# A change to a kernel

A Trainium2 kernel in raw Bass. Each change is traced through the code before it is run; then its result is given, and at the end why.

## The inputs

From the reference program:

~~~python
kernel_name = 'mk_xattn_ffn_d1_seqx_r4_87dd29'
~~~

The reference program's inputs, by name, type and shape:

~~~text
x: float32 [4, 512, 512]
ctx_1024: float32 [4, 512, 256]
L0_xattn_in_proj_w: float32 [512, 256]
L0_xattn_conv_w: float32 [512, 4]
L0_xattn_conv_b: float32 [512]
L0_xattn_x_proj_w: float32 [48, 512]
L0_xattn_dt_proj_w: float32 [512, 16]
L0_xattn_dt_proj_b: float32 [512]
L0_xattn_A_log: float32 [512, 16]
L0_xattn_D: float32 [512]
L0_ffn_w_gate: float32 [2048, 512]
L0_ffn_w_up: float32 [2048, 512]
L0_ffn_w_down: float32 [512, 2048]
L0_ffn_ln_weight: float32 [2048]
~~~

## The kernel

This version passes the check below. Parts that the changes do not touch are left out, as marked.

~~~python
from contextlib import ExitStack
import concourse.bass as bass
from concourse import mybir
F32 = mybir.dt.float32
BF16 = mybir.dt.bfloat16
ALU = mybir.AluOpType
ACT = mybir.ActivationFunctionType
AX = mybir.AxisListType
P = 128
NB, L, E = 4, 512, 512
DM, DS, DR, TAPS = 256, 16, 16, 4
KE = E // P
KL = L // P
KM = DM // P
INNER = 2048
KI = INNER // P
NJ = INNER // 512
TILES = NB * KL
B_AT, C_AT, XD = 32, 48, 64
LN_EPS, Q_EPS, RMS_EPS = 1e-5, 1e-5, 1e-6
MAGIC = 1.5 * 2.0 ** 23
WELEMS = float(INNER * E)
class Steps:
    def __init__(self, eng, sem, started):
        self.eng, self.sem, self.started, self.base, self.n = eng, sem, started, 0, 0
    def done(self, ins):
        ins.then_inc(self.sem, 1)
        self.n += 1
    def wait(self):
        value = self.base + self.n
        value = value if isinstance(value, int) else self.eng.compute_val(value)
        self.eng.wait_ge(self.started, 1)
        self.eng.wait_ge(self.sem, value)
    def enter(self, i, each):
        self.start, self.base, self.n, self.each = self.base + self.n, self.base + self.n + i * each, 0, each
# ... lines 36 to 41 stand in the diff
        def sb(name, shape, dt=F32):
            return es.enter_context(nc.sbuf_tensor(name, shape, dt))
        def sem(name):
            return es.enter_context(nc.semaphore(name))
        arena = sb("arena", [P, 200 * 256])
        def part(at, kib):
# ... lines 48 to 53 stand in the diff
        dt_s = part(117, 2)
        xdbl = part(144, 2)
        dt_lo = part(146, 2)
        corr_s = part(120, 8)
        e_s = part(128, 8)
# ... lines 59 to 63 left out
        dA = part(96, 16).rearrange("p (s k l) -> p s k l", s=2, k=KE)
        dB = part(112, 16).rearrange("p (s k e) -> p s k e", s=2, k=KL)
        hs = part(128, 16).rearrange("p (s k l) -> p s k l", s=2, k=KE)
        ps_ = part(144, 16).rearrange("p (s k l) -> p s k l", s=2, k=KE)
        c_bc = part(160, 4).rearrange("p (s l) -> p s l", s=2)
# ... lines 69 to 88 stand in the diff
        diag_d = sb("diag_d", [P, KE, P])
        bT = sb("bT", [P, NB, KL, DS])
        a_neg = sb("a_neg", [P, KE, DS])
        cw = sb("cw", [P, KE, TAPS])
# ... lines 93 to 109 stand in the diff
            in_proj_done tap0_done conv_steps u_ready xdbl_psum xdbl_ready dt_lo_ready xT_psum bT_ready
# ... lines 111 to 119 stand in the diff
        out_stored = [sem("out_stored0"), sem("out_stored1")]
# ... lines 121 to 129 stand in the diff
        @block.sync
        def _(sp):
            def load(dst, src, s):
                sp.dma_start(dst, src).then_inc(S[s], 16)
            load(in_s, in_t.rearrange("(k p) n -> p k n", p=P), "ctx_loaded")
            load(ctx, ctx_t.rearrange("(k p) n -> p k n", p=P), "ctx_loaded")
            load(cw[:], conv_w.rearrange("(k p) n -> p k n", p=P), "consts_loaded")
# ... lines 137 to 140 left out
            sp.wait_ge(S["started"], 1)
# ... lines 142 to 146 left out
            def store_c(b):
                sp.wait_ge(S["xdbl_ready"], b + 1)
                sp.dma_start(c_dram[b, :, :], xdbl[C_AT:XD, :]).then_inc(S["c_stored"], 16)
            def load_weight(w):
                for k in range(4):
                    sp.dma_start(wt[:, k, :], w_all[w * 4 + k, :, :]).then_inc(w_loaded[k], 16)
            load_weight(0)
            def store_weight(w, more):
                for k in range(4):
                    if more:
                        hold(sp, "w_cut", w * 4 + k + 5)
                        sp.dma_start(wt[:, k, :], w_all[w * 4 + k + 4, :, :]).then_inc(w_loaded[k], 16)
                    hold(sp, "w_staged", w * 4 + k + 1)
                    sp.dma_start(wq_dram[w * 4 + k, :, :], wq_stage[:, k, :]).then_inc(wq_stored[k], 16)
            store_c(0)
            with sp.Fori(0, 2) as w:
                store_c(w + 1)
# ... lines 164 to 170 stand in the diff
            def load_c(b):
                with sp.Fori(0, DS // 2) as j:
                    for s in range(2):
                        sp.wait_ge(S["p_ready"], b * (2 * DS) + j * 4 + 2 * s + 6)
                        sp.dma_start(c_bc[:, s, :], c_dram[b, j * 2 + s, :].partition_broadcast(P)
# ... lines 176 to 181 stand in the diff
            load_w(part(0, 16).bitcast(BF16).rearrange("p (k n) -> p k n", k=4), 0, "wg_loaded")
            load_c(2)
            sp.wait_ge(S["y_kept"], 2)
            load_w(part(16, 16).bitcast(BF16).rearrange("p (k n) -> p k n", k=4), 4, "wu_loaded")
            load_c(3)
# ... lines 187 to 213 stand in the diff
            pool.sem_inc(out_stored[0], 16)
            pool.sem_inc(out_stored[1], 16)
            own.done(nc.gpsimd.memset(ident[:], 0.0))
            own.wait()
            nc.gpsimd.affine_select(out=ident[:], in_=ident[:], compare_op=ALU.not_equal, fill=1.0, base=0,
                                    pattern=[[-1, P]], channel_multiplier=1).then_inc(S["consts_set"], 1)
            nc.gpsimd.memset(mhalf[:], -0.5).then_inc(S["consts_set"], 1)
            def one_plus_e(b):
                hold(pool, "exp_ready", b + 1)
                nc.gpsimd.tensor_scalar(w_s, e_s, 1.0, 1.0, ALU.mult, ALU.add).then_inc(S["w_ready"], 1)
            def delta_du(b):
                hold(pool, "sum_ready", b + 2)
                nc.gpsimd.tensor_tensor(delta_u[:, b, 0, :, :].rearrange("p k l -> p (k l)"),
                                        delta_u[:, b, 0, :, :].rearrange("p k l -> p (k l)"), corr_s,
                                        ALU.subtract).then_inc(S["delta_ready"], 1)
                hold(pool, "delta_ready", b + 1,
                     "duT_psum", b + 1)
                nc.gpsimd.tensor_tensor(du_s, delta_u[:, b, 0, :, :], delta_u[:, b, 1, :, :],
                                        ALU.mult).then_inc(S["du_ready"], 1)
# ... lines 233 to 237 left out
            with pool.Fori(0, NB) as b:
                with pool.Fori(0, DS // 2) as j:
                    for s in range(2):
                        k = b * DS + j * 2 + s
                        pool.wait_ge(c_loaded[s], (b * (DS // 2) + j + 1) * 16)
                        hold(pool, "y_added", k + 1)
                        for half in range(2):
                            hold(pool, "scan_done", k * 4 + 2 * half + 2 + PRIME)
# ... lines 246 to 288 stand in the diff
                for g in range(2):
                    b = p * 2 + g
                    for k in range(KE):
                        hold(act, "in_proj_done", b * KE + k + 1)
                        nc.scalar.activation(delta_u[:, b, 1, k, :], ps[:, 4 * g + k, :], ACT.Identity,
                                             bias=cb[:, k:k + 1],
                                             scale=cw[:, k, TAPS - 1:TAPS]).then_inc(S["tap0_done"], 1)
                for g in range(2):
# ... lines 297 to 299 left out
                    nc.scalar.activation(u, u, ACT.Silu).then_inc(S["u_ready"], 1)
# ... lines 301 to 303 left out
            def sum_weight(w):
                for k in (2, 3):
                    hold(act, w_loaded[k], w * 16 + 16, "w_summed_act", w * 2 + k - 1)
                    nc.scalar.activation(w_junk, wt[:, k, :], ACT.Abs,
                                         accum_out=wstat[:, bass.ds(w * 4 + k, 1)]).then_inc(S["w_summed_act"], 1)
            def softplus(b):
                hold(act, "xdbl_psum", b + 1,
                     "c_stored", b * 16 + 16)
                nc.scalar.activation(xdbl[0:XD, :], ps[0:XD, 4, :], ACT.Copy).then_inc(S["xdbl_ready"], 1)
                hold(act, "xT_psum", b + 1)
                nc.scalar.activation(bT[:, b, :, :],
                                     ps[:, 5, 0:KL * XD].rearrange("p (k n) -> p k n", k=KL)[:, :, B_AT:C_AT],
                                     ACT.Copy).then_inc(S["bT_ready"], 1)
# ... lines 317 to 319 left out
                own.wait()
                nc.scalar.activation(e_s, e_s, ACT.Exp, scale=-1.0).then_inc(S["exp_ready"], 1)
# ... lines 322 to 325 left out
            def scale_weight(w):
                for k in range(4):
                    hold(act, "w_inv_ready", w + 1)
                    nc.scalar.activation(wt[:, k, :], wt[:, k, :], ACT.Identity, bias=magic[:],
                                         scale=winv[:, bass.ds(w, 1)]).then_inc(S["w_scaled"], 1)
            def keep_duT(b):
                hold(act, "duT_psum", b + 2)
                nc.scalar.activation(turned[:, b, :, :], ps[:, 4:8, :], ACT.Copy).then_inc(S["duT_ready"], 1)
# ... lines 334 to 347 left out
            with act.Fori(0, NB) as b:
                with act.Fori(0, DS // 2) as j:
                    for s in range(2):
                        k = b * DS + j * 2 + s
                        hold(act, "dBu_ready", k * 4 + 4)
                        for i in range(KL):
                            nc.scalar.activation(dB[:, s, i, :], turned[:, b, i, :], ACT.Copy,
                                                 scale=bT[:, b, i, bass.ds(j * 2 + s, 1)]).then_inc(S["dB_ready"], 1)
                        for i in range(KE):
# ... lines 357 to 411 stand in the diff
            def step(ins):
                own.done(ins)
                own.wait()
            dve.sem_inc(S["scan_done"], PRIME)
            dve.sem_inc(S["w_mean_done"], 1)
            dve.sem_inc(S["w_cut"], 4)
            dve.sem_inc(S["sum_ready"], 1)
            dve.sem_inc(S["corr_ready"], 1)
# ... lines 420 to 425 stand in the diff
            step(nc.vector.memset(magic[:], MAGIC))
            step(nc.vector.memset(dt_lo[0:32, :], 1.0))
            dve.wait_ge(S["consts_loaded"], 16 * 8)
            dve.wait_ge(S["consts_set"], 2)
            step(nc.vector.tensor_copy(identb[:], ident[:]))
            for k in range(KE):
                own.done(nc.vector.tensor_scalar(diag_d[:, k, :], ident[:], dsk[:, k:k + 1], None, ALU.mult))
            own.wait()
            nc.vector.memset(wstat[:], 0.0).then_inc(S["dve_consts"], 1)
            def conv(b, g):
                v = delta_u[:, b, 1, :, :]
                for i in range(1, TAPS):
                    for k in range(KE):
# ... lines 439 to 442 left out
                        nc.vector.scalar_tensor_tensor(
                            out=v[:, k, i:], in0=ps[:, 4 * g + k, 0:L - i], scalar=cw[:, k, TAPS - 1 - i:TAPS - i],
                            in1=v[:, k, i:], op0=ALU.mult, op1=ALU.add).then_inc(S["conv_steps"], 1)
# ... lines 446 to 448 left out
            def softplus(b):
# ... lines 450 to 452 left out
                nc.vector.scalar_tensor_tensor(out=corr_s, in0=w_s, scalar=1.0, in1=e_s, op0=ALU.subtract,
                                               op1=ALU.subtract).then_inc(S["corr_ready"], 1)
                dve.wait_ge(S["ln_ready"], b + 1)
                d = delta_u[:, b, 0, :, :].rearrange("p k l -> p (k l)")
                nc.vector.scalar_tensor_tensor(out=d, in0=ps[:, 0:4, :].rearrange("p k l -> p (k l)"), scalar=0.0,
                                               in1=d, op0=ALU.max, op1=ALU.add).then_inc(S["sum_ready"], 1)
            def sum_weight(w):
                for k in (0, 1):
                    dve.wait_ge(w_loaded[k], w * 16 + 16)
                    nc.vector.tensor_reduce(out=wstat[:, bass.ds(w * 4 + k, 1)], in_=wt[:, k, :], axis=AX.X,
                                            op=ALU.add, apply_absolute_value=True).then_inc(S["w_summed"], 1)
            def mean_weight(w):
# ... lines 465 to 469 left out
                nc.vector.reciprocal(winv[:, bass.ds(w, 1)], m).then_inc(S["w_inv_ready"], 1)
# ... lines 471 to 483 left out
            nc.vector.tensor_scalar(a_neg[:], a_neg[:], -1.0, None, ALU.mult).then_inc(S["a_ready"], 1)
# ... lines 485 to 492 left out
            def scan(b, j, s):
                k = b * DS + j * 2 + s
                dve.wait_ge(S["p_ready"], k * 2 + 6)
                for i in range(KE):
                    dve.wait_ge(S["dA_ready"], k * 4 + i + 1)
                    dve.wait_ge(S["dBu_ready"], k * 4 + i + 1 + PRIME)
                    nc.vector.tensor_tensor_scan(out=hs[:, s, i, :], data0=dA[:, s, i, :], data1=ps[:, 4 + i, :],
                                                 initial=0.0, op0=ALU.mult, op1=ALU.add).then_inc(S["scan_done"], 1)
            def keep_y(b):
                dve.wait_ge(S["y_added"], b * DS + DS + 2)
                nc.vector.tensor_copy(turned[:, b, :, :], ps[:, 0:4, :]).then_inc(S["y_kept"], 1)
# ... lines 504 to 508 left out
            with dve.Fori(1, NB) as b:
                scan(b, 0, 0)
                scan(b, 0, 1)
                keep_y(b - 1)
                with dve.Fori(1, DS // 2) as j:
# ... lines 514 to 617 stand in the diff
                for k in range(KE):
                    for c in range(KM):
                        last = mm(ps[:, 4 * g + k, :], in_s[:, c, k * P:(k + 1) * P], ctx[:, c, bass.ds(b * L, L)],
                                  start=(c == 0), stop=(c == KM - 1))
                    last.then_inc(S["in_proj_done"], 1)
            def project(b):
                pe.wait_ge(S["u_ready"], b + 1)
                pe.wait_ge(S["duT_ready"], b + 1 if isinstance(b, int) and b == 0 else b)
                for k in range(KE):
                    last = mm(ps[0:XD, 4, :], xp_s[:, k, :], delta_u[:, b, 1, k, :], start=(k == 0),
                              stop=(k == KE - 1))
                last.then_inc(S["xdbl_psum"], 1)
                hold(pe, "xdbl_ready", b + 1)
                for k in range(KL):
                    last = nc.tensor.transpose(ps[:, 5, k * XD:(k + 1) * XD], xdbl[0:XD, k * P:(k + 1) * P],
                                               ident[0:XD, 0:XD])
                last.then_inc(S["xT_psum"], 1)
                pe.wait_ge(S["dt_lo_ready"], b + 1)
                pe.wait_ge(S["sum_ready"], b + 1)
                for k in range(KE):
                    last = mm(ps[:, k, :], dt_s[0:DR + 1, k * P:(k + 1) * P], dt_lo[0:DR + 1, :], start=True,
                              stop=True)
                last.then_inc(S["v_psum"], 1)
            def turn_du(b):
                pe.wait_ge(S["du_ready"], b + 1)
                pe.wait_ge(S["w_mean_done"], b + 1 if not isinstance(b, int) else b)
                for i in range(KL):
                    for k in range(KE):
                        last = nc.tensor.transpose(ps[:, 4 + i, k * P:(k + 1) * P], du_s[:, k, i * P:(i + 1) * P],
                                                   ident[:])
                last.then_inc(S["duT_psum"], 1)
# ... lines 649 to 653 left out
            pe.wait_ge(S["conv_steps"], (NB + 2) * (KE * 3))
            project(0)
            with pe.Fori(0, NB - 1) as b:
# ... lines 657 to 662 left out
                for k in range(4):
                    last = mm(ps[:, 6, 0:1], ones[:], wstat[:, bass.ds(b * 4 + k, 1)], start=(k == 0), stop=(k == 3))
                last.then_inc(S["w_total"], 1)
            pe.wait_ge(S["w_mean_done"], NB)
            turn_du(NB - 1)
            def turn(k, s, i):
                pe.wait_ge(S["dB_ready"], k * 4 + 4)
                pe.wait_ge(S["scan_done"], k * 4 + i + 1 + PRIME - 4)
                for c in range(KL):
                    last = nc.tensor.transpose(ps[:, 4 + i, c * P:(c + 1) * P], dB[:, s, c, i * P:(i + 1) * P],
                                               ident[:])
                last.then_inc(S["dBu_ready"], 1)
            def add(k, s, i, stop):
                pe.wait_ge(S["p_ready"], k * 2 + i // 2 + 1 + PRIME)
                last = mm(ps[:, i, :], ident[:], ps_[:, s, i, :], start=False, stop=stop)
                if i == KE - 1:
                    last.then_inc(S["y_added"], 1)
            def batch(b, first, last_batch):
                if not first:
                    pe.wait_ge(S["y_kept"], b)
# ... lines 683 to 689 left out
                for s in range(2):
                    for i in range(KE):
                        if not last_batch:
                            turn(b * DS + DS + s, s, i)
                        add(b * DS + DS - 2 + s, s, i, s == 1)
            for s in range(2):
                for i in range(KE):
                    turn(s, s, i)
            batch(0, True, False)
# ... lines 699 to 763 stand in the diff
    from concourse.bass_utils import run_bass_kernel_spmd
    g = {k: np.asarray(v) for k, v in inputs.items()}
    w_down = g["L0_ffn_w_down"].T.reshape(4, 4, P, E).transpose(0, 2, 1, 3).reshape(4, P, INNER)
    arrays = {
        "x": g["x"],
        "ctx_t": g["ctx_1024"].reshape(NB * L, DM).T,
# ... lines 770 to 787 left out
~~~

## The check

Each version is built for the chip and then run in the instruction-level simulator with its race detector on. The run must end, and the outputs must be finite and agree with the reference within bounds. A version can fail by a data race, a semaphore race, a deadlock, NaN or inf, wrong values, a read of memory that it has not written, or a refusal by the build. The simulator fills memory that was never written with NaN and refuses most reads of bytes that still belong to an earlier tile. The race detector takes semaphore waits and drains, with what follows from them, as order. Queue order serves between TensorE's matmuls and transposes, except in the row-tile case below; on another engine it does not order a compute instruction's write after an earlier compute instruction's read, whatever the distance. It also counts as data races, when nothing orders them, two engines on one PSUM bank and 32-partition quadrant, reads included; two matmuls from different row tiles of one tiling mode into one bank and quadrant; and two Pool instructions in which different Q7 cores both read or both write the same 16 partitions, the cores being counted from each operand's start partition. A wait on an engine's compute instruction covers its earlier compute instructions. Most reads of SBUF or PSUM bytes last written under another tensor's name are refused, padding included.

## Change 1, to the kernel above

~~~diff
--- before.py
+++ after.py
@@ -36,6 +36,8 @@
     def leave(self, times):
         assert self.n == self.each, f"{self.n} steps in the loop's body"
         self.base, self.n = self.start + times * self.each, 0
+def tile(n):
+    return 0 <= n < TILES
 def mixer_ffn(nc, x, ctx_t, in_t, conv_w, conv_b, xp_t, dt_t, dt_b, a_log, d_skip, w_all, ln_w, out):
     es = ExitStack()
     with es:
@@ -48,6 +50,7 @@
             return arena[:, at * 256:(at + kib) * 256]
         delta_u = part(0, 64).rearrange("p (b w k l) -> p b w k l", b=NB, w=2, k=KE)
         turned = part(64, 32).rearrange("p (b k e) -> p b k e", b=NB, k=KL)
+        y_rows = part(64, 32).rearrange("p (t l) -> p t l", t=TILES)
         ctx = part(96, 16).rearrange("p (k n) -> p k n", k=KM)
         xp_s = part(112, 1).rearrange("p (k n) -> p k n", k=KE)
         in_s = part(113, 4).rearrange("p (k n) -> p k n", k=KM)
@@ -69,20 +72,18 @@
         wg = part(0, 16).bitcast(BF16).rearrange("p (k n) -> p k n", k=4)
         wu = part(16, 16).bitcast(BF16).rearrange("p (k n) -> p k n", k=4)
         wd = part(32, 16).bitcast(BF16).rearrange("p (k n) -> p k n", k=KI)
-        q1T = part(48, 16).bitcast(BF16).rearrange("p (b k n) -> p b k n", b=NB, k=KE)
-        xt = part(96, 8).rearrange("p (k n) -> p k n", k=4)
-        zh = part(104, 8).rearrange("p (k n) -> p k n", k=4)
-        tt = part(112, 8).rearrange("p (k n) -> p k n", k=4)
-        yg = part(120, 8).rearrange("p (k n) -> p k n", k=4)
-        q1 = part(192, 4).bitcast(BF16).rearrange("p (k n) -> p k n", k=4)
+        q1T = part(48, 16).bitcast(BF16).rearrange("p (t k n) -> p t k n", t=TILES, k=KE)
+        x_all = part(168, 32).rearrange("p (t n) -> p t n", t=TILES)
+        lnw = part(96, 8)
+        q2T = part(104, 8).bitcast(BF16).rearrange("p (s k n) -> p s k n", s=2, k=KI)
+        sg = part(112, 4).rearrange("p (s n) -> p s n", s=2)
+        o_s = part(116, 4).rearrange("p (s n) -> p s n", s=2)
+        sq_out = part(120, 4).bitcast(BF16)
+        sz = part(124, 2)
+        xn = part(126, 2)
         h2 = part(128, 16).rearrange("p (s n) -> p s n", s=2)
         p2 = part(144, 16).rearrange("p (s n) -> p s n", s=2)
         q2 = part(160, 8).bitcast(BF16).rearrange("p (s n) -> p s n", s=2)
-        lnw = part(168, 8)
-        q2T = part(176, 8).bitcast(BF16).rearrange("p (s k n) -> p s k n", s=2, k=KI)
-        sg = part(184, 4).rearrange("p (s n) -> p s n", s=2)
-        o_s = part(188, 4).rearrange("p (s n) -> p s n", s=2)
-        sq_out = part(196, 4).bitcast(BF16)
         ident = sb("ident", [P, P])
         identb = sb("identb", [P, P], BF16)
         ones = sb("ones", [P, P])
@@ -93,17 +94,22 @@
         cb = sb("cb", [P, KE])
         dsk = sb("dsk", [P, KE])
         magic = sb("magic", [P, 1])
-        mhalf = sb("mhalf", [P, 4])
+        mhalf = sb("mhalf", [P, 3])
+        q1 = sb("q1", [P, E], BF16)
         wstat = sb("wstat", [P, 3 * 4])
         wmean = sb("wmean", [P, 3])
         winv = sb("winv", [P, 3])
-        bst = sb("bst", [P, 4, 6])
-        mv = sb("mv", [P, 4, 2])
-        var_e, rstd, scl, bia, am4, s4 = [sb(n, [P, 4]) for n in ("var_e", "rstd", "scl", "bia", "am4", "s4")]
-        gsc, usc, ssq, amax, msq, rms, crm, mx, aq, dsc = [
-            sb(n, [P, TILES]) for n in ("gsc", "usc", "ssq", "amax", "msq", "rms", "crm", "mx", "aq", "dsc")]
+        bst = sb("bst", [P, 2, 6])
+        mv = sb("mv", [P, 2, 2])
+        var3, rstd3 = sb("var3", [P, 3]), sb("rstd3", [P, 3])
+        bia = sb("bia", [P, 2])
+        am = sb("am", [P, 1])
+        s1 = sb("s1", [P, 1])
+        scales = sb("scales", [P, TILES, 2])
+        ssq, amax, crm, mx, aq, dsc = [sb(n, [P, TILES]) for n in ("ssq", "amax", "crm", "mx", "aq", "dsc")]
         ps = es.enter_context(nc.psum_tensor("ps", [P, 8, 512], F32))
         ps_q = ps[:, 6:8, :].rearrange("p a n -> p (a n)").bitcast(BF16).rearrange("p (k n) -> p k n", k=KI)
+        ps_q1 = ps[:, 5, 0:256].bitcast(BF16).rearrange("p (k n) -> p k n", k=KE)
         c_dram = nc.dram_tensor("c_rows", [NB, DS, L], F32).ap()
         wq_dram = nc.dram_tensor("w_ternary", [12, P, INNER], BF16).ap()
         names = """consts_loaded ctx_loaded started consts_set act_consts dve_consts
@@ -111,9 +117,9 @@
             v_psum exp_ready w_ready ln_ready corr_ready sum_ready delta_ready du_ready duT_psum duT_ready c_stored
             w_summed w_summed_act w_total w_mean_done w_inv_ready w_scaled w_cut w_staged a_ready
             dA_ready dB_ready dBu_ready scan_done p_ready y_added y_kept
-            lnw_loaded wg_loaded wu_loaded wd_loaded x_loaded var_ready rstd_ready zh_ready zt_ready sz_ready yg_ready
-            yT_psum x1_ready xn_ready q1_ready q1T_psum q1T_ready bias_ready bias2_ready
-            g_psum u_psum sg_ready h_ready ssq_ready p2_ready msq_ready rms_ready aq_ready tq_ready q_ready
+lnw_loaded wg_loaded wu_loaded wd_loaded x_loaded var_ready rstd_ready bias_ready sz_ready yg_ready
+            yT_psum x1_ready xn_ready q1_ready q1T_psum q1T_ready
+            g_psum u_psum sg_ready h_ready ssq_ready p2_ready aq_ready tq_ready q_ready
             qT_psum qT_ready down_psum fin_done dve_steps act_steps pool_steps""".split()
         S = {n: sem(n) for n in names}
         c_loaded = [sem("c_loaded0"), sem("c_loaded1")]
@@ -121,9 +127,11 @@
         w_loaded = [sem(f"w_loaded{k}") for k in range(4)]
         wq_stored = [sem(f"wq_stored{k}") for k in range(4)]
         PRIME = 8
+        STEPS = range(-2, TILES + 2)
         def hold(eng, *waits):
             values = [v if isinstance(v, int) else eng.compute_val(v) for v in waits[1::2]]
-            eng.wait_ge(S["started"], 1)
+            if not all(isinstance(v, int) for v in values):
+                eng.wait_ge(S["started"], 1)
             for name, v in zip(waits[0::2], values):
                 eng.wait_ge(S[name] if isinstance(name, str) else name, v)
         block = es.enter_context(nc.Block())
@@ -164,7 +172,6 @@
                 store_weight(w, True)
             store_c(3)
             store_weight(2, False)
-            load(lnw, ln_w.partition_broadcast(P), "lnw_loaded")
             sp.wait_ge(S["c_stored"], 16 * 5)
             for s in range(4):
                 sp.wait_ge(wq_stored[s], 16 * 3 + 16)
@@ -176,6 +183,9 @@
                                      ).then_inc(c_loaded[s], 16)
             def load_w(dst, first, s):
                 load(dst, wq_dram[first:first + 4, :, :].rearrange("k p n -> p k n"), s)
+            x_v = x.rearrange("b (k p) n -> p (b k) n", p=P)
+            out_v = out.rearrange("b (k p) n -> p (b k) n", p=P)
+            load(x_all, x_v, "x_loaded")
             load_c(0)
             load_c(1)
             sp.wait_ge(S["y_kept"], 1)
@@ -187,27 +197,20 @@
             sp.wait_ge(S["y_kept"], 3)
             load_w(part(32, 16).bitcast(BF16).rearrange("p (k n) -> p k n", k=4), 8, "wd_loaded")
             sp.wait_ge(S["y_kept"], 4)
-            x_v = x.rearrange("b (k p) n -> p b k n", p=P)
-            out_v = out.rearrange("b (k p) n -> p (b k) n", p=P)
-            def load_x(b):
-                load(xt, x_v[:, b, :, :], "x_loaded")
+            load(lnw, ln_w.partition_broadcast(P), "lnw_loaded")
             def store_out(t, s):
                 sp.wait_ge(S["fin_done"], t + 2)
                 sp.dma_start(out_v[:, t, :], o_s[:, s, :]).then_inc(out_stored[s], 16)
-            load_x(0)
-            with sp.Fori(0, NB - 1) as b:
-                sp.wait_ge(S["x1_ready"], b + 1)
-                load_x(b + 1)
-                for i in range(4):
-                    store_out(b * 4 + i, i % 2)
-            for t in range(TILES - 4, TILES):
-                store_out(t, t % 2)
+            with sp.Fori(0, TILES // 2) as i:
+                for s in range(2):
+                    store_out(i * 2 + s, s)
             for s in range(2):
                 sp.wait_ge(out_stored[s], 16 * (TILES // 2) + 16)
         @block.gpsimd
         def _(pool):
             own = Steps(pool, S["pool_steps"], S["started"])
             pool.sem_inc(S["p_ready"], PRIME)
+            pool.sem_inc(S["yg_ready"], 1)
             for k in range(4):
                 pool.sem_inc(wq_stored[k], 16)
             pool.sem_inc(S["c_stored"], 16)
@@ -246,43 +249,36 @@
                             nc.gpsimd.tensor_tensor(
                                 ps_[:, s, 2 * half:2 * half + 2, :], hs[:, s, 2 * half:2 * half + 2, :],
                                 c_bc[:, s:s + 1, :].to_broadcast([P, 2, L]), ALU.mult).then_inc(S["p_ready"], 1)
-            def power(i, dst, src):
-                nc.gpsimd.tensor_tensor(dst, src, mhalf[:, 0:src.shape[1]], ALU.pow).then_inc(S["rstd_ready"], 1)
-            def gate(b):
-                hold(pool, "var_ready", b * 2 + 1)
-                power(0, rstd[:], var_e[:])
-                hold(pool, "sz_ready", b * 4 + 4)
-                nc.gpsimd.tensor_tensor(yg, turned[:, b, :, :], tt, ALU.mult).then_inc(S["yg_ready"], 1)
-            def norm2(b):
-                hold(pool, "var_ready", b * 2 + 2)
-                power(1, rstd[:], var_e[:])
-            def tile(t, s, chain):
-                if chain:
-                    hold(pool, "msq_ready", t)
-                    nc.gpsimd.tensor_tensor(rms[:, bass.ds(t - 1, 1)], msq[:, bass.ds(t - 1, 1)], mhalf[:, 0:1],
-                                            ALU.pow).then_inc(S["rms_ready"], 1)
-                if s is not None:
-                    hold(pool, "h_ready", t * 4 + 6, "q_ready", t + 1)
-                    nc.gpsimd.tensor_tensor(p2[:, s, :], h2[:, s, :], lnw, ALU.mult).then_inc(S["p2_ready"], 1)
+            def power(n, first, last):
+                hold(pool, "var_ready", n)
+                nc.gpsimd.tensor_tensor(rstd3[:, first:last], var3[:, first:last], mhalf[:, first:last],
+                                        ALU.pow).then_inc(S["rstd_ready"], 1)
+            def gate(g):
+                hold(pool, "sz_ready", g + 1)
+                nc.gpsimd.tensor_tensor(y_rows[:, g, :], y_rows[:, g, :], sz, ALU.mult).then_inc(S["yg_ready"], 1)
+            def weigh(t, s, half):
+                hold(pool, "h_ready", t * 4 + 2 * half + 4, "q_ready", t + 1)
+                w = slice(half * 1024, half * 1024 + 1024)
+                nc.gpsimd.tensor_tensor(p2[:, s, w], h2[:, s, w], lnw[:, w], ALU.mult).then_inc(S["p2_ready"], 1)
+            with pool.Fori(0, 5) as g:
+                power(g + 1, 1, 2)
+                gate(g)
             hold(pool, "lnw_loaded", 16)
-            gate(0)
-            norm2(0)
-            tile(0, 0, False)
-            tile(1, 1, True)
-            with pool.Fori(0, NB - 1) as b:
-                gate(b + 1)
-                tile(b * 4 + 2, 0, True)
-                norm2(b + 1)
-                tile(b * 4 + 3, 1, True)
-                tile(b * 4 + 4, 0, True)
-                tile(b * 4 + 5, 1, True)
-            tile(14, 0, True)
-            tile(15, 1, True)
-            tile(16, None, True)
+            for t in STEPS:
+                if tile(t - 1) or tile(t + 2):
+                    power(t + 8, 0 if tile(t + 2) else 2, 3 if tile(t - 1) else 2)
+                if tile(t):
+                    weigh(t, t % 2, 0)
+                if tile(t + 7):
+                    gate(t + 7)
+                if tile(t):
+                    weigh(t, t % 2, 1)
         @block.scalar
         def _(act):
             own = Steps(act, S["act_steps"], S["started"])
             act.sem_inc(S["duT_ready"], 1)
+            act.sem_inc(S["q1T_ready"], 2)
+            act.sem_inc(S["ssq_ready"], 1)
             act.sem_inc(S["w_summed_act"], 1)
             act.wait_ge(S["consts_loaded"], 16 * 8)
             def conv(p):
@@ -357,55 +353,42 @@
                             hold(act, "scan_done", k * 4 + i + 1)
                             nc.scalar.activation(dA[:, s, i, :], delta_u[:, b, 0, i, :], ACT.Exp,
                                                  scale=a_neg[:, i, bass.ds(j * 2 + s, 1)]).then_inc(S["dA_ready"], 1)
-            def gate(b):
-                hold(act, "bias_ready", b + 1)
-                for i in range(4):
-                    nc.scalar.activation(tt[:, i, :], xt[:, i, :], ACT.Silu, bias=bia[:, i:i + 1],
-                                         scale=rstd[:, i:i + 1]).then_inc(S["sz_ready"], 1)
-            def norm2(b):
-                hold(act, "bias2_ready", b + 1)
-                for i in range(4):
-                    nc.scalar.activation(zh[:, i, :], turned[:, b, i, :], ACT.Identity, bias=bia[:, i:i + 1],
-                                         scale=rstd[:, i:i + 1]).then_inc(S["xn_ready"], 1)
-            def keep_q1(b):
-                hold(act, "q1T_psum", b + 1)
-                nc.scalar.activation(q1T[:, b, :, :], ps_q.rearrange("p k n -> p (k n)").rearrange(
-                    "p (k n) -> p k n", k=KE), ACT.Copy).then_inc(S["q1T_ready"], 1)
-            def tile(t, s, chain, turn):
+            def gate(n, g):
+                hold(act, "bias_ready", n, "yg_ready", g + 1)
+                nc.scalar.activation(sz, x_all[:, g, :], ACT.Silu, bias=bia[:, 1:2],
+                                     scale=rstd3[:, 1:2]).then_inc(S["sz_ready"], 1)
+            def norm(n, t):
+                hold(act, "bias_ready", n, "q1_ready", t + 1)
+                nc.scalar.activation(xn, x_all[:, t, :], ACT.Identity, bias=bia[:, 0:1],
+                                     scale=rstd3[:, 0:1]).then_inc(S["xn_ready"], 1)
+            with act.Fori(0, 5) as g:
+                gate(g + 1, g)
+            for t in STEPS:
+                s = t % 2
                 for j in range(NJ):
-                    if s is not None:
+                    if j == 2 and tile(t - 1):
+                        hold(act, "aq_ready", t)
+                        nc.scalar.activation(p2[:, 1 - s, :], p2[:, 1 - s, :], ACT.Identity, bias=magic[:],
+                                             scale=aq[:, t - 1:t]).then_inc(S["tq_ready"], 1)
+                    if tile(t):
                         hold(act, "g_psum", t * 4 + j + 1,
                              "h_ready", t * 4 + j + 1)
                         nc.scalar.activation(sg[:, j % 2, :], ps[:, j % 2, :], ACT.Silu,
-                                             scale=gsc[:, bass.ds(t, 1)]).then_inc(S["sg_ready"], 1)
-                    if j == 1 and turn is not None:
+                                             scale=scales[:, t, 0:1]).then_inc(S["sg_ready"], 1)
+                    if j == 0 and tile(t + 2):
+                        norm(t + 8, t + 2)
+                    if j == 0 and tile(t + 7):
+                        gate(t + 8, t + 7)
+                    if j == 1 and tile(t - 2):
                         hold(act, "qT_psum", t - 1)
-                        nc.scalar.activation(q2T[:, turn, :, :], ps_q, ACT.Copy).then_inc(S["qT_ready"], 1)
-                    if j == 3 and chain is not None:
-                        hold(act, "aq_ready", t)
-                        nc.scalar.activation(p2[:, chain, :], p2[:, chain, :], ACT.Identity, bias=magic[:],
-                                             scale=aq[:, bass.ds(t - 1, 1)]).then_inc(S["tq_ready"], 1)
-                if s is not None:
-                    hold(act, "h_ready", t * 4 + 6)
+                        nc.scalar.activation(q2T[:, s, :, :], ps_q, ACT.Copy).then_inc(S["qT_ready"], 1)
+                    if j == 1 and tile(t + 1):
+                        hold(act, "q1T_psum", t + 3)
+                        nc.scalar.activation(q1T[:, t + 1, :, :], ps_q1, ACT.Copy).then_inc(S["q1T_ready"], 1)
+                if tile(t):
+                    hold(act, "h_ready", t * 4 + 6, "ssq_ready", t + 1)
                     nc.scalar.activation(sq_out, h2[:, s, :], ACT.Square,
-                                         accum_out=ssq[:, bass.ds(t, 1)]).then_inc(S["ssq_ready"], 1)
-            gate(0)
-            norm2(0)
-            keep_q1(0)
-            tile(0, 0, None, None)
-            tile(1, 1, 0, None)
-            with act.Fori(0, NB - 1) as b:
-                gate(b + 1)
-                tile(b * 4 + 2, 0, 1, 0)
-                norm2(b + 1)
-                tile(b * 4 + 3, 1, 0, 1)
-                keep_q1(b + 1)
-                tile(b * 4 + 4, 0, 1, 0)
-                tile(b * 4 + 5, 1, 0, 1)
-            tile(14, 0, 1, 0)
-            tile(15, 1, 0, 1)
-            tile(16, None, 1, 0)
-            tile(17, None, None, 1)
+                                         accum_out=ssq[:, t:t + 1]).then_inc(S["ssq_ready"], 1)
         @block.vector
         def _(dve):
             own = Steps(dve, S["dve_steps"], S["started"])
@@ -420,6 +403,7 @@
             dve.sem_inc(S["conv_steps"], 2 * KE * 3)
             dve.sem_inc(S["h_ready"], 2)
             dve.sem_inc(S["q_ready"], 2)
+            dve.sem_inc(S["q1_ready"], 1)
             dve.sem_inc(S["fin_done"], 1)
             nc.vector.memset(xp_s, 0.0).then_inc(S["started"], 1)
             step(nc.vector.memset(ones[:], 1.0))
@@ -514,104 +498,101 @@
                     for s in range(2):
                         scan(b, j, s)
             keep_y(NB - 1)
-            def stats(src):
-                for i in range(4):
-                    own.done(nc.vector.bn_stats(bst[:, i, :], src[:, i, :]))
+            def variance(cols, chain):
+                for c, n in cols:
+                    own.done(nc.vector.bn_stats(bst[:, c, :], x_all[:, n, :]))
                 own.wait()
-                for i in range(4):
-                    own.done(nc.vector.bn_aggr(mv[:, i, :], bst[:, i, :]))
+                for c, n in cols:
+                    own.done(nc.vector.bn_aggr(mv[:, c, :], bst[:, c, :]))
+                if chain is not None:
+                    dve.wait_ge(S["ssq_ready"], chain + 2)
+                    own.done(nc.vector.tensor_scalar(var3[:, 2:3], ssq[:, chain:chain + 1], scales[:, chain, 1:2],
+                                                     1.0 / INNER, ALU.mult, ALU.mult))
                 own.wait()
-                nc.vector.tensor_scalar(var_e[:], mv[:, :, 1], LN_EPS, None, ALU.add).then_inc(S["var_ready"], 1)
-            def gate(b):
-                hold(dve, "x_loaded", b * 16 + 16)
-                stats(xt)
-                dve.wait_ge(S["rstd_ready"], b * 2 + 1)
-                nc.vector.scalar_tensor_tensor(out=bia[:], in0=mv[:, :, 0], scalar=-1.0, in1=rstd[:], op0=ALU.mult,
+                if cols:
+                    first, last = cols[0][0], cols[-1][0] + 1
+                    own.done(nc.vector.tensor_scalar(var3[:, first:last], mv[:, first:last, 1], LN_EPS, None,
+                                                     ALU.add))
+                if chain is not None:
+                    own.done(nc.vector.tensor_scalar(var3[:, 2:3], var3[:, 2:3], scales[:, chain, 1:2], RMS_EPS,
+                                                     ALU.mult, ALU.add))
+                own.wait()
+                dve.sem_inc(S["var_ready"], 1)
+            def bias(n, first, last):
+                dve.wait_ge(S["rstd_ready"], n)
+                nc.vector.scalar_tensor_tensor(out=bia[:, first:last], in0=mv[:, first:last, 0], scalar=-1.0,
+                                               in1=rstd3[:, first:last], op0=ALU.mult,
                                                op1=ALU.mult).then_inc(S["bias_ready"], 1)
-            def norm2(b):
-                dve.wait_ge(S["yT_psum"], b + 1)
-                nc.vector.tensor_tensor(turned[:, b, :, :], ps[:, 4:8, :], xt, ALU.add).then_inc(S["x1_ready"], 1)
-                hold(dve, "x1_ready", b + 1)
-                stats(turned[:, b, :, :])
-                dve.wait_ge(S["rstd_ready"], b * 2 + 2)
-                nc.vector.scalar_tensor_tensor(out=bia[:], in0=mv[:, :, 0], scalar=-1.0, in1=rstd[:], op0=ALU.mult,
-                                               op1=ALU.mult).then_inc(S["bias2_ready"], 1)
-                dve.wait_ge(S["xn_ready"], b * 4 + 4)
-                step(nc.vector.tensor_reduce(out=am4[:], in_=zh, axis=AX.X, op=ALU.max, apply_absolute_value=True))
-                step(nc.vector.tensor_scalar(am4[:], am4[:], Q_EPS, None, ALU.max))
-                step(nc.vector.reciprocal(s4[:], am4[:]))
-                step(nc.vector.tensor_scalar(s4[:], s4[:], 127.0, None, ALU.mult))
-                step(nc.vector.tensor_scalar(gsc[:, bass.ds(b * 4, 4)], am4[:], 1.0 / 127.0, wmean[:, 0:1], ALU.mult,
-                                             ALU.mult))
-                step(nc.vector.tensor_scalar(usc[:, bass.ds(b * 4, 4)], am4[:], 1.0 / 127.0, wmean[:, 1:2], ALU.mult,
-                                             ALU.mult))
-                for i in range(4):
-                    own.done(nc.vector.tensor_scalar(tt[:, i, :], zh[:, i, :], s4[:, i:i + 1], MAGIC, ALU.mult,
-                                                     ALU.add))
+            def quantize(t):
+                dve.wait_ge(S["xn_ready"], t + 1)
+                step(nc.vector.tensor_reduce(out=am[:], in_=xn, axis=AX.X, op=ALU.max, apply_absolute_value=True))
+                step(nc.vector.tensor_scalar(am[:], am[:], Q_EPS, None, ALU.max))
+                own.done(nc.vector.reciprocal(s1[:], am[:]))
+                own.done(nc.vector.tensor_scalar(scales[:, t, :], wmean[:, 0:2], am[:], 1.0 / 127.0, ALU.mult,
+                                                 ALU.mult))
                 own.wait()
-                nc.vector.tensor_scalar(q1, tt, MAGIC, 127.0, ALU.subtract, ALU.min).then_inc(S["q1_ready"], 1)
-            def tile(t, s, chain, last):
-                one, two = bass.ds(t - 1, 1), bass.ds(t - 2, 1)
+                step(nc.vector.tensor_scalar(s1[:], s1[:], 127.0, None, ALU.mult))
+                step(nc.vector.tensor_scalar(xn, xn, s1[:], MAGIC, ALU.mult, ALU.add))
+                dve.wait_ge(S["q1T_psum"], t + 1)
+                nc.vector.tensor_scalar(q1[:], xn, MAGIC, 127.0, ALU.subtract, ALU.min).then_inc(S["q1_ready"], 1)
+            def row_scale(t):
+                one = slice(t - 1, t)
+                dve.wait_ge(S["rstd_ready"], t + 8)
+                step(nc.vector.tensor_tensor(crm[:, one], rstd3[:, 2:3], scales[:, t - 1, 1:2], ALU.mult))
+                step(nc.vector.tensor_scalar(mx[:, one], amax[:, one], crm[:, one], Q_EPS, ALU.mult, ALU.max))
+                step(nc.vector.reciprocal(aq[:, one], mx[:, one]))
+                nc.vector.tensor_scalar(aq[:, one], aq[:, one], crm[:, one], 127.0, ALU.mult,
+                                        ALU.mult).then_inc(S["aq_ready"], 1)
+                own.done(nc.vector.tensor_scalar(dsc[:, one], mx[:, one], 1.0 / 127.0, wmean[:, 2:3], ALU.mult,
+                                                 ALU.mult))
+            hold(dve, "x_loaded", 16)
+            with dve.Fori(0, 5) as g:
+                own.enter(g, 3)
+                variance([(1, g)], None)
+                bias(g + 1, 1, 2)
+            own.leave(5)
+            for t in STEPS:
+                s = t % 2
                 for j in range(NJ):
-                    if s is not None:
+                    if tile(t - 1) and j == 3:
+                        dve.wait_ge(S["tq_ready"], t)
+                        nc.vector.tensor_scalar(q2[:, 1 - s, :], p2[:, 1 - s, :], MAGIC, 127.0, ALU.subtract,
+                                                ALU.min).then_inc(S["q_ready"], 1)
+                    if tile(t):
                         dve.wait_ge(S["sg_ready"], t * 4 + j + 1)
                         dve.wait_ge(S["u_psum"], t * 4 + j + 1)
                         nc.vector.tensor_tensor(h2[:, s, j * 512:(j + 1) * 512], sg[:, j % 2, :], ps[:, 2 + j % 2, :],
                                                 ALU.mult).then_inc(S["h_ready"], 1)
-                    if chain is not None and j == 0:
-                        dve.wait_ge(S["ssq_ready"], t)
-                        step(nc.vector.tensor_scalar(msq[:, one], ssq[:, one], usc[:, one], 1.0 / INNER, ALU.mult,
-                                                     ALU.mult))
-                        nc.vector.tensor_scalar(msq[:, one], msq[:, one], usc[:, one], RMS_EPS, ALU.mult,
-                                                ALU.add).then_inc(S["msq_ready"], 1)
-                    if chain is not None and j == 1:
-                        dve.wait_ge(S["p2_ready"], t)
-                        step(nc.vector.tensor_reduce(out=amax[:, one], in_=p2[:, chain, :], axis=AX.X, op=ALU.max,
-                                                     apply_absolute_value=True))
-                    if chain is not None and j == 2:
-                        dve.wait_ge(S["rms_ready"], t)
-                        step(nc.vector.tensor_tensor(crm[:, one], rms[:, one], usc[:, one], ALU.mult))
-                        step(nc.vector.tensor_scalar(mx[:, one], amax[:, one], crm[:, one], Q_EPS, ALU.mult, ALU.max))
-                        step(nc.vector.reciprocal(aq[:, one], mx[:, one]))
-                        nc.vector.tensor_scalar(aq[:, one], aq[:, one], crm[:, one], 127.0, ALU.mult,
-                                                ALU.mult).then_inc(S["aq_ready"], 1)
-                        step(nc.vector.tensor_scalar(dsc[:, one], mx[:, one], 1.0 / 127.0, wmean[:, 2:3], ALU.mult,
-                                                     ALU.mult))
-                    if last is not None and j == 3:
+                    if j == 0 and (tile(t - 1) or tile(t + 2)):
+                        if tile(t + 2):
+                            dve.wait_ge(S["yT_psum"], t + 3)
+                            nc.vector.tensor_tensor(x_all[:, t + 2, :], ps[:, 5, :], x_all[:, t + 2, :],
+                                                    ALU.add).then_inc(S["x1_ready"], 1)
+                            dve.wait_ge(S["x1_ready"], t + 3)
+                        cols = [(c, t + ahead) for c, ahead in ((0, 2), (1, 7)) if tile(t + ahead)]
+                        variance(cols, t - 1 if tile(t - 1) else None)
+                        if cols:
+                            bias(t + 8, 0, len(cols))
+                    if j == 1 and tile(t - 1):
+                        dve.wait_ge(S["p2_ready"], t * 2)
+                        step(nc.vector.tensor_reduce(out=amax[:, t - 1:t], in_=p2[:, 1 - s, :], axis=AX.X,
+                                                     op=ALU.max, apply_absolute_value=True))
+                        row_scale(t)
+                    if j == 2 and tile(t + 2):
+                        quantize(t + 2)
+                    if j == 3 and tile(t - 2):
                         dve.wait_ge(S["down_psum"], t - 1)
-                        dve.wait_ge(out_stored[last], ((t - 2) // 2) * 16 + 16 if isinstance(t, int)
-                                    else (t - 2 - last) * 8 + 16)
+                        dve.wait_ge(out_stored[s], (t - 2) // 2 * 16 + 16)
                         nc.vector.scalar_tensor_tensor(
-                            out=o_s[:, last, :], in0=ps[:, 4, :], scalar=dsc[:, two],
-                            in1=part(64, 32)[:, bass.ds((t - 2) * 512, 512)], op0=ALU.mult,
-                            op1=ALU.add).then_inc(S["fin_done"], 1)
-                    if chain is not None and j == 3:
-                        dve.wait_ge(S["tq_ready"], t)
-                        nc.vector.tensor_scalar(q2[:, chain, :], p2[:, chain, :], MAGIC, 127.0, ALU.subtract,
-                                                ALU.min).then_inc(S["q_ready"], 1)
-            gate(0)
-            norm2(0)
-            tile(0, 0, None, None)
-            tile(1, 1, 0, None)
-            with dve.Fori(0, NB - 1) as b:
-                own.enter(b, 8 + 4 * 5 + 10 + 4 + 4 * 2)
-                gate(b + 1)
-                tile(b * 4 + 2, 0, 1, 0)
-                norm2(b + 1)
-                tile(b * 4 + 3, 1, 0, 1)
-                tile(b * 4 + 4, 0, 1, 0)
-                tile(b * 4 + 5, 1, 0, 1)
-            own.leave(NB - 1)
-            tile(14, 0, 1, 0)
-            tile(15, 1, 0, 1)
-            tile(16, None, 1, 0)
-            tile(17, None, None, 1)
+                            out=o_s[:, s, :], in0=ps[:, 4, :], scalar=dsc[:, t - 2:t - 1],
+                            in1=x_all[:, t - 2, :], op0=ALU.mult, op1=ALU.add).then_inc(S["fin_done"], 1)
         @block.tensor
         def _(pe):
             mm = nc.tensor.matmul
             pe.sem_inc(S["dBu_ready"], PRIME)
             pe.sem_inc(S["y_added"], 2)
             pe.sem_inc(S["duT_psum"], 1)
+            pe.sem_inc(S["q1T_psum"], 1)
             pe.wait_ge(S["ctx_loaded"], 32)
             def conv(b, g):
                 pe.wait_ge(S["conv_steps"], (b + 1) * (KE * 3))
@@ -699,65 +680,54 @@
             with pe.Fori(1, NB - 1) as b:
                 batch(b, False, False)
             batch(NB - 1, False, True)
-            def gate(b):
-                pe.wait_ge(S["yg_ready"], b + 1)
-                for i in range(KL):
-                    for k in range(KE):
-                        last = nc.tensor.transpose(ps[:, 4 + i, k * P:(k + 1) * P], yg[:, k, i * P:(i + 1) * P],
-                                                   ident[:])
+            def turn_y(t):
+                b, i = t // KL, t % KL
+                pe.wait_ge(S["yg_ready"], b * KE + KE + 1)
+                if t > 0:
+                    pe.wait_ge(S["x1_ready"], t)
+                pe.wait_ge(S["q1T_ready"], t + 1)
+                for k in range(KE):
+                    last = nc.tensor.transpose(ps[:, 5, k * P:(k + 1) * P],
+                                               y_rows[:, b * KE + k, i * P:(i + 1) * P], ident[:])
                 last.then_inc(S["yT_psum"], 1)
-            def turn_q1(b):
-                pe.wait_ge(S["q1_ready"], b + 1)
-                q1_ps = ps_q.rearrange("p k n -> p (k n)").rearrange("p (k n) -> p k n", k=KE)
-                for k in range(KE):
-                    for i in range(KL):
-                        last = nc.tensor.transpose(q1_ps[:, k, i * P:(i + 1) * P], q1[:, i, k * P:(k + 1) * P],
-                                                   identb[:])
-                last.then_inc(S["q1T_psum"], 1)
-            def tile(t, b, i, s, down, gated=None):
+            pe.wait_ge(S["y_kept"], NB)
+            turn_y(0)
+            for t in STEPS:
+                s = t % 2
+                if t == 0:
+                    for loaded in ("wg_loaded", "wu_loaded", "wd_loaded"):
+                        pe.wait_ge(S[loaded], 16)
                 for j in range(NJ):
-                    if s is not None:
+                    if tile(t):
+                        if j == 0:
+                            pe.wait_ge(S["q1T_ready"], t + 3)
                         pe.wait_ge(S["h_ready"], t * 4 + j + 1)
                         for bank, w, done in ((j % 2, wg, "g_psum"), (2 + j % 2, wu, "u_psum")):
                             for c in range(KE):
-                                last = mm(ps[:, bank, :], q1T[:, b, c, i * P:(i + 1) * P],
-                                          w[:, c, j * 512:(j + 1) * 512], start=(c == 0), stop=(c == KE - 1))
+                                last = mm(ps[:, bank, :], q1T[:, t, c, :], w[:, c, j * 512:(j + 1) * 512],
+                                          start=(c == 0), stop=(c == KE - 1))
                             last.then_inc(S[done], 1)
-                    if j == 0 and down is not None:
-                        if gated is not None:
-                            pe.wait_ge(S["x1_ready"], gated + 1)
+                    if j == 0 and tile(t - 2):
                         pe.wait_ge(S["q_ready"], t + 1)
                         for c in range(KI):
-                            last = nc.tensor.transpose(ps_q[:, c, :], q2[:, down, c * P:(c + 1) * P], identb[:])
+                            last = nc.tensor.transpose(ps_q[:, c, :], q2[:, s, c * P:(c + 1) * P], identb[:])
                         last.then_inc(S["qT_psum"], 1)
-                    if j == 2 and down is not None:
+                    if j == 1 and tile(t + 1):
+                        pe.wait_ge(S["q1_ready"], t + 3)
+                        if tile(t + 2):
+                            pe.wait_ge(S["x1_ready"], t + 3)
+                        for k in range(KE):
+                            last = nc.tensor.transpose(ps_q1[:, k, :], q1[:, k * P:(k + 1) * P], identb[:])
+                        last.then_inc(S["q1T_psum"], 1)
+                    if j == 2 and tile(t - 2):
                         pe.wait_ge(S["qT_ready"], t - 1)
                         pe.wait_ge(S["fin_done"], t - 1)
                         for c in range(KI):
-                            last = mm(ps[:, 4, :], q2T[:, down, c, :], wd[:, c, :], start=(c == 0),
+                            last = mm(ps[:, 4, :], q2T[:, s, c, :], wd[:, c, :], start=(c == 0),
                                       stop=(c == KI - 1))
                         last.then_inc(S["down_psum"], 1)
-            pe.wait_ge(S["y_kept"], NB)
-            gate(0)
-            turn_q1(0)
-            pe.wait_ge(S["q1T_ready"], 1)
-            for s in ("wg_loaded", "wu_loaded", "wd_loaded"):
-                pe.wait_ge(S[s], 16)
-            tile(0, 0, 0, 0, None)
-            tile(1, 0, 1, 1, None)
-            with pe.Fori(0, NB - 1) as b:
-                tile(b * 4 + 2, b, 2, 0, 0)
-                pe.wait_ge(S["fin_done"], b * 4 + 2)
-                gate(b + 1)
-                tile(b * 4 + 3, b, 3, 1, 1, b + 1)
-                turn_q1(b + 1)
-                pe.wait_ge(S["q1T_ready"], b + 2)
-                tile(b * 4 + 4, b + 1, 0, 0, 0)
-                tile(b * 4 + 5, b + 1, 1, 1, 1)
-            tile(14, NB - 1, 2, 0, 0)
-            tile(15, NB - 1, 3, 1, 1)
-            tile(16, None, None, None, 0)
-            tile(17, None, None, None, 1)
+                    if j == 3 and tile(t + 3):
+                        turn_y(t + 3)
 def kernel(**inputs):
     import numpy as np
     import concourse.bacc as bacc
~~~

### Trace

1. Hunks in order.
- `tile(n)` bounds test.
- `y_rows` view over KiB 64-96 of the arena.
- Phase 3 layout: `x_all` 168-200, `lnw` 96, `q2T` 104, `sg` 112, `o_s` 116, `sq_out` 120, `sz` 124, `xn` 126.
- `q1` gets its own tensor, `mhalf` has 3 columns, and there are new small tensors plus `ps_q1` in bank 5.
- Semaphore names are cut.
- `hold` skips `started` when all values are ints.
- SP: x is loaded whole before `load_c(0)`, `lnw` after `y_kept` 4; the store loop has 8 trips.
- Pool, ACT, DVE and PE run one loop of five gates (PE has none) and then an unrolled pipeline, t = -2..17.

2. Space. The arena is 204800 B. The others, padded to 32 B: `ident` 512, `identb` 256, `ones` 512, `diag_d` 2048, `bT` 1024, `a_neg` 256, `cw` 64, `cb`/`dsk`/`magic`/`mhalf` 128, `q1` 1024, `wstat` 64, `wmean`/`winv` 64, `bst` 64, `mv`/`var3`/`rstd3`/`bia`/`am`/`s1` 192, `scales` 128, six [P,16] tensors 384. That is 6720, so 211520 in all. The Trainium skill's SBUF page gives about 208 KiB usable. It fits by about 1,300 B.

3. Do the arena parts overlap in phase 3? `q2T` is 2·16·128·2 B = 8 KiB (104-112), `q2` 160-168, `x_all` 16·2 KiB = 168-200, `q1T` 16·4·128·2 B = 16 KiB at 48-64. Nothing overlaps.

4. Is the early x load safe? SP first waits `c_stored` 80 and all `wq_stored` at 64, so weight staging is over. The scan's buffers end at KiB 164. Where `wt`, `wq_stage`, `w_junk` and `du_s` lie is left out. The weight buffers are finished by those waits; `du_s` cannot be checked. `lnw` over `dA` waits `y_kept` 4, which follows the last scan.

5. `hold` without `started`: does an int wait lose an order? `started` rises with DVE's memset of `xp_s`. Primes such as `sum_ready` are made by the engine that also raises the semaphore. `c_stored` is primed by Pool, which `started` never ordered; ACT's wait for 16 precedes the first real store, since that store needs `xdbl_ready`. PE's matmuls that read `xp_s` follow its wait for `conv_steps`, which DVE raises after that memset.

6. First loop. DVE `own.enter(g, 3)`: bn_stats, bn_aggr and one tensor_scalar make 3 steps, as the assert wants. `var_ready` reaches g+1, Pool `power(g+1,1,2)`, `rstd_ready` g+1, `bias_ready` g+1, ACT `gate`, `sz_ready` g+1, Pool multiplies `y_rows[:, g]`. `yg_ready`, primed 1, becomes g+2. `sz` is rewritten only at `yg_ready` g+1, after gate g-1 has read it. Closed.

7. Counts in the pipeline. `power` and `variance` run for t = -2..16 under the same condition: n = t+8, 6 to 24, on both sides. `bias` runs while `cols` is non-empty, t = -2..13, giving t+8, which `norm` and `gate` expect. At t = 9 and later `cols` has one entry, and `bias(…,0,1)` is right. At t = 14 `power(22, 2, 3)` meets `variance([], 13)`, which writes only `var3[:, 2:3]`.

8. Can Pool overwrite `rstd3`, or DVE `bia`, while ACT reads them? For t up to 8, Pool's `gate(t+7)` waits `sz_ready` t+8 before the next `power`, and ACT issues `norm` before `gate`, so both are covered. From t = 9 there is no gate. DVE's `quantize(t+2)` then waits `xn_ready` t+3 before the next `var_ready`. DVE's own `bias` read has no step, but the next `own.wait()` is on later DVE instructions and covers it.

9. Bank 5 has three users. PE `turn_y(t)` waits `x1_ready` t and `q1T_ready` t+1. First trips: `turn_y(0)` needs `q1T_ready` 1 (primed 2); at t=-2 `turn_y(1)` needs x1 1; at t=-1 the q1 transpose needs `q1_ready` 2 and `x1_ready` 2, then `turn_y(2)` needs `q1T_ready` 3, prime 2 plus copy 0. Middle, t=5: transpose q1(6) needs x1 8, meaning row 7 was read; `turn_y(8)` needs `q1T_ready` 9, copies 0..6.
 End: at t=13 q1(14) is written with no `turn_y(16)` behind it, and at t=14 q1(15) goes into the same bank. Could ACT still be reading q1(14)? At t=14, j=0, PE waits `q1T_ready` 17, prime 2 plus 15 copies, which includes copy 14. Closed by that line.

10. Are the gates ahead of `turn_y(t+3)`? It needs gates up to 4·((t+3)//4)+3, at most t+6. Pool makes gate t+6 in step t-1. `turn_y(4)`, at t=1, needs `yg_ready` 9, gates 0..7, and gate 7 is in step 0. The x1 write to row t+2 follows `yT_psum`, which follows ACT's gate read of that row.

11. Slots. `h2[s]`: DVE in step t-1 waited `p2_ready` 2(t-1) and `ssq_ready` t, prime 1 plus squares 0..t-2. So both readers of tile t-2 are done. `p2[s]`: Pool waits `q_ready` t+1, prime 2 plus tiles 0..t-2. `q2T[s]`: ACT waits `qT_psum` t-1, whose transposes follow `down(t-4)` on PE. `q1`: DVE waits `q1T_psum` t+1. `xn`: ACT waits `q1_ready` t+1. `q2` at t=16 over tile 13: DVE's `down_psum` 14 in step 15 follows those transposes. `o_s` waits `out_stored[s]`. All close.

12. Deadlock in step t. PE j0 needs q of t-2 (DVE step t-1, j3). PE j1 needs x1 of t+2 (DVE j0, after h0) and q1 of t+1 (DVE step t-1). DVE j0 needs Pool's power, first in its step; Pool's previous step ends on h3 of t-1. ACT j0 `norm` needs that bias; ACT j1 needs PE j1. DVE j1 needs `p2_ready` 2t, from Pool step t-1. DVE j2 needs xn and `q1T_psum` t+3 (PE j1). ACT j2 needs `aq_ready` (DVE j1). DVE j3 needs `tq_ready` and `down_psum` (PE j2, after ACT j1 `qT_ready` and DVE's previous fin). No cycle. Pool's `weigh(t,…,0)` needs h1 only, and its `gate(t+7)` needs ACT j0.

13. Is `dsc` read before it is settled? It ends `row_scale` with no wait. Tile 15: written in step 16, read in step 17 with no `variance` between. `down_psum` 16 rests on PE's `q_ready` 18, a later DVE instruction than `dsc`. Ordered.

14. Values and operands. `scales` = wmean·am/127 matches the old `gsc` and `usc`; `var3[2]` repeats the msq formula; `turn_y` uses the same index map as the old gate; the residual reads x1 in `x_all`. bf16 `ps_q1` takes 1 KiB of one bank. Pool touches no PSUM. The Trainium skill lets VectorE take one PSUM input, and each new operation has at most one.

15. Weighing. No fault was found. The riskiest access is q1(15)'s write to bank 5, closed by `pe.wait_ge(S["q1T_ready"], t + 3)`; the x load over left-out placements is what remains unseen. The forecast is a pass.

Verdict before the run: it passes the check (chance of passing: 86 in 100).

### Result

The version passed the check.

## Why change 1 passed

A near version failed with a data race:

~~~text
PsumBankConflict: PSUM bank conflict (core 0): DVE READ(ps) and the earlier PE WRITE(ps) both use PSUM bank 5, partitions 0-31, and nothing orders them: the earlier instruction is PE instruction #1460 and engine DVE is only synchronized with PE instructions through #1456.
Prior Instruction I-4306 :  PE Matmult out=[dt.float32@ps_set+2944:[[4096, 128], [1, 128]]] in=[dt.float32@ident_set:[[128, 128], [1, 128]], dt.float32@arena_set+18048:[[51200, 128], [1, 128]]] start_tensor_calc=True stop_tensor_calc=True is_transpose=True tile_size=(128, 128) tile_position=(0, 0)  update:S[yT_psum]++1
[cut]
~~~

From that version to this one:

~~~diff
--- before.py
+++ after.py
@@ -684,4 +684,6 @@
                 b, i = t // KL, t % KL
                 pe.wait_ge(S["yg_ready"], b * KE + KE + 1)
+                if t > 0:
+                    pe.wait_ge(S["x1_ready"], t)
                 pe.wait_ge(S["q1T_ready"], t + 1)
                 for k in range(KE):
~~~

The weakest place is PSUM bank 5 in the first pipeline step. `turn_y(0)` fills it, DVE reads it into `x_all[:, 0, :]`, and `turn_y(1)` refills it at t=-2, j=3. There `yg_ready` 5 only counts gates, and `q1T_ready` 2 is met by the prime alone. The q1 transpose is skipped, because `tile(t + 1)` is `tile(-1)`. Only `pe.wait_ge(S["x1_ready"], t)` with t=1 orders the refill after DVE's read.

The near version lacks those two lines. In its message the PE write lands at `ps_set+2944`, which is bank 5 (2560) plus 384, k=3. It reads `arena_set+18048`, which is row 3, column 128 of `y_rows` (start 16384). So it is the last transpose of `turn_y(1)`, instruction #1460. DVE is synchronized through #1456, four before it, which fits the last transpose of `turn_y(0)`. The DVE read is not printed in full; it is likely the first x1 add.

From `turn_y(2)` on, the q1 transpose's `pe.wait_ge(S["x1_ready"], t + 3)` already covers the refill. The deciding rule is the checker's and the message's: two engines on one bank and quadrant need an order. The Trainium skill's PSUM page reports the same as a hardware error.

The trace in hindsight. The forecast was right. Step 9 decided it: "at t=-2 `turn_y(1)` needs x1 1" is the wait that the near version lacks, though the step does not say that only this trip depends on it. Step 12's "needs h1 only" leaves out the `q_ready` t+1 that step 11 names; DVE raises it in step t-1, so no cycle follows. Recounted: 6720 B of small tensors and about 1,300 B spare, `power` counts 6 to 24, `turn_y(8)` at `q1T_ready` 9, copy 14 at 17. Step 2 takes 32 B padding that no printed line states. Step 4 left the placement of `du_s` unchecked, since its waits finish the weight buffers wherever they lie; the pass settles for the checker both that early x load and the fit in SBUF. Step 15 named q1(15)'s write as riskiest; the near run shows `turn_y(1)`.

To carry over. When a software pipeline makes several engines take turns in one PSUM bank, check the first trips separately: find the wait that orders each refill after the last read when primed semaphores already pass and the usual intermediate stage is skipped.
